# A change to a kernel

A Trainium2 kernel in raw Bass. Each change is traced through the code before it is run; then its result is given, and at the end why.

## The inputs

From the reference program:

~~~python
kernel_name = 'mk_prb_d1_jaxref_r8_f38f38'
_drawn_inputs = setup_inputs
def setup_inputs(seed: int=0):
    np.random.seed(seed)
    _w = jnp.asarray
    def _L0_attn_setup():
        import jax, jax.numpy as jnp
        import numpy as np
        B, L, D, H = (4, 512, 256, 16)
        HD = D // H
        EPS = 1e-09
        def phi(x):
            return jax.nn.elu(x) + 1.0
        key = jax.random.key(seed)
        k1, k2, k3 = jax.random.split(key, 3)
        x = jax.random.normal(k1, (B, L, D), dtype=jnp.float32)
        W_qkv = jax.random.normal(k2, (3 * D, D), dtype=jnp.float32) * D ** (-0.5)
        W_out = jax.random.normal(k3, (D, D), dtype=jnp.float32) * D ** (-0.5)
        return {'x': x, 'W_qkv': W_qkv, 'W_out': W_out}
    _L0_attn_in = _L0_attn_setup()
    def _L0_ffn_setup():
        import jax, jax.numpy as jnp
        import numpy as np
        HID = 256
        E = 8
        TOP_K = 2
        F = 176
        FS = 352
        SCALE = 2.5
        key = jax.random.key(seed)
        ks = jax.random.split(key, 8)
        s = 0.02
        return {'hidden_states': jax.random.normal(ks[0], (1, 256, HID), jnp.float32), 'w_router': jax.random.normal(ks[1], (HID, E), jnp.float32) * s, 'w_gate': jax.random.normal(ks[2], (E, HID, F), jnp.float32) * s, 'w_up': jax.random.normal(ks[3], (E, HID, F), jnp.float32) * s, 'w_down': jax.random.normal(ks[4], (E, F, HID), jnp.float32) * s, 'ws_gate': jax.random.normal(ks[5], (HID, FS), jnp.float32) * s, 'ws_up': jax.random.normal(ks[6], (HID, FS), jnp.float32) * s, 'ws_down': jax.random.normal(ks[7], (FS, HID), jnp.float32) * s}
    _L0_ffn_in = _L0_ffn_setup()
    _d = {'L0_attn_x': _L0_attn_in['x'], 'L0_attn_W_qkv': _L0_attn_in['W_qkv'], 'L0_attn_W_out': _L0_attn_in['W_out'], 'L0_ffn_w_router': _L0_ffn_in['w_router'], 'L0_ffn_w_gate': _L0_ffn_in['w_gate'], 'L0_ffn_w_up': _L0_ffn_in['w_up'], 'L0_ffn_w_down': _L0_ffn_in['w_down'], 'L0_ffn_ws_gate': _L0_ffn_in['ws_gate'], 'L0_ffn_ws_up': _L0_ffn_in['ws_up'], 'L0_ffn_ws_down': _L0_ffn_in['ws_down']}
    _x0 = _d['L0_attn_x']
    _d['L0_attn_x'] = jax.random.normal(jax.random.fold_in(jax.random.key(seed), 1), (4, 512, 256), dtype=_x0.dtype)
    del _x0
    return _d
def setup_inputs(seed=0):
    import zlib
    import numpy as np
    out = dict(_drawn_inputs(seed))
    spreads = {}
    factors = {'L0_ffn_ws_gate': 2.882,
     'L0_ffn_ws_up': 2.852,
     'L0_ffn_ws_down': 2.846,
     'L0_ffn_w_router': 8.432}
    for name, (base, spread) in spreads.items():
        noise = np.random.default_rng([zlib.crc32(name.encode()), seed]).standard_normal(out[name].shape)
        drawn = base * np.exp(spread * noise) if base else spread * noise
        out[name] = jnp.asarray(drawn.astype(out[name].dtype))
    for name, factor in factors.items():
        out[name] = (out[name] * factor).astype(out[name].dtype)
    return out
~~~

## The kernel

This version passes the check below. Parts that the changes do not touch are left out, as marked.

~~~python
from contextlib import ExitStack
import concourse.bass as bass
from concourse import mybir
F32 = mybir.dt.float32
F32R = mybir.dt.float32r
F16 = mybir.dt.float16
I32 = mybir.dt.int32
ALU = mybir.AluOpType
ACT = mybir.ActivationFunctionType
AX = mybir.AxisListType.X
EARLY = 3
P = 128
T = 2048
D = 256
KD = D // P
NT = T // P
GT = 512
NG = T // GT
TG = GT // P
E = 8
F = 176
FH = F // 2
FS = 352
SCH = [(0, 128), (128, 128), (256, 96)]
NS = 39
SCALE = 2.5
HD_SCALE = 0.25
EPS_LN = 1e-5
EPS_ATT = 1e-9
C_ID, C_TRI, C_DESC, C_RESET, C_THR, C_I40, C_I128, C_TOK, C_END = (
    0, 128, 256, 264, 392, 408, 448, 576, 608)
W_OUT = KD * 3 * D
W_SDN = KD * 2 * FS
W_COLS = W_SDN + 3 * D
EG = KD * 2 * F
ED = 2 * D
B_K, B_V, B_Q, B_PROJ, B_ROUTE = 0, 1, 2, 6, 7
L_OFF, R_OFF, T_OFF, TAB_OFF = 0, 128, 256, 384
W_EQ, W_EK, W_RQ, W_RK, W_NUM, W_P, W_KC, W_KVC, W_SLOTS = range(0, 18, 2)
UNITS = 2 * NG
CHUNKS = 3 * NG
WD = (0, W_OUT, W_OUT + KD * D)
WS = (0, W_SDN, W_SDN + 2 * D, W_COLS)
WS_ROWS = (P, P, SCH[2][1])
def wait_if(eng, s, n):
    if not (isinstance(n, int) and n <= 0):
        eng.wait_ge(s, n)
def proj_bank(n):
    return B_ROUTE if n in (5, 7) else B_PROJ
def build(nc, x, consts, wr, wqkv, wout, wsgu, wsdn_a, wsdn_b, egu, edn, out):
    xn_dram = nc.dram_tensor("xn_rows", (T, D), F32).ap()
    y_dram = nc.dram_tensor("y_rows", (NS * P, D), F32).ap()
    with ExitStack() as ctx:
        def sb(name, shape, dt):
            return ctx.enter_context(nc.sbuf_tensor(name, shape, dt))
        def sem(name):
            return ctx.enter_context(nc.semaphore(name))
        ps = ctx.enter_context(nc.psum_tensor("ps", [P, 8, 512], F32))
        x_acc = sb("x_acc", [P, NT, D], F32)
        xT_hi = sb("xT_hi", [P, KD, T], F32R)
        xT_lo = sb("xT_lo", [P, KD, T], F32R)
        w_hi = sb("w_hi", [P, W_COLS], F32R)
        w_lo = sb("w_lo", [P, W_COLS], F32R)
        wr_raw = sb("wr_raw", [P, KD * E], F32)
        wr_hi = sb("wr_hi", [P, KD * E], F32R)
        wr_lo = sb("wr_lo", [P, KD * E], F32R)
        eg_hi = sb("eg_hi", [P, E * EG], F32R)
        eg_lo = sb("eg_lo", [P, E * EG], F32R)
        ed_hi = sb("ed_hi", [FH, E * ED], F32R)
        ed_lo = sb("ed_lo", [FH, E * ED], F32R)
        e_raw = sb("e_raw", [P, EG + ED], F32)
        t_hi = sb("t_hi", [P, 4, GT], F32R)
        t_lo = sb("t_lo", [P, 4, GT], F32R)
        work = sb("work", [P, W_SLOTS, GT], F32)
        xg = sb("xg", [P, 4, D], F32)
        cst = sb("cst", [P, C_END], F32)
        ones = sb("ones", [P, P], F32)
        stats = sb("stats", [P, TG, 6], F32)
        mv = sb("mv", [P, NT, 2], F32)
        std = sb("std", [P, NT], F32)
        rz = sb("rz", [P, NT, E], F32)
        rp = sb("rp", [P, NT, E], F32)
        rc = sb("rc", [P, NT, E], F32)
        m1_mem = sb("m1", [P, NT * E], F32)
        m2 = sb("m2", [P, NT, E], F32)
        small = sb("small", [P, 8, NT], F32)
        wgt = sb("wgt", [P, 2, NT], F32)
        pm_i = sb("pm_i", [P, 2 * NT], I32)
# ... lines 89 to 101 left out
        stat_s, var_ready, std_ready, rstd_ready, xn_ready = (
            sem(n) for n in ("stat_s", "var_ready", "std_ready", "rstd_ready", "xn_ready"))
        tr_ready, xT_hi_ready, xT_lo_ready, logits_ready = (
            sem(n) for n in ("tr_ready", "xT_hi_ready", "xT_lo_ready", "logits_ready"))
        ones_ready, wr_hi_s, wr_lo_s = sem("ones_ready"), sem("wr_hi_s"), sem("wr_lo_s")
        wd_hi_s, wd_lo_s, ws_hi_s, ws_lo_s, e_hi_s, e_lo_s = (
            sem(n) for n in ("wd_hi_s", "wd_lo_s", "ws_hi_s", "ws_lo_s", "e_hi_s", "e_lo_s"))
        k_ready, v_ready, q_ready, k_act, q_act = (
            sem(n) for n in ("k_ready", "v_ready", "q_ready", "k_act", "q_act"))
        phik_s, kv_s, kc_s, kvc_s, phiq_s = (sem(n) for n in ("phik_s", "kv_s", "kc_s", "kvc_s", "phiq_s"))
        den_s, num_s, ln_s, rec_s, out_s, o_hi, o_lo = (
            sem(n) for n in ("den_s", "num_s", "ln_s", "rec_s", "out_s", "o_hi", "o_lo"))
        proj_ready, acc_done = sem("proj_ready"), sem("acc_done")
        rt, z_ready, ez_ready, mask_ready, prefix_ready = (
            sem(n) for n in ("rt", "z_ready", "ez_ready", "mask_ready", "prefix_ready"))
        hot_ready, hot_used, tab_ready, tok_ready, etab_ready, slots_ready = (
            sem(n) for n in ("hot_ready", "hot_used", "tab_ready", "tok_ready", "etab_ready", "slots_ready"))
        gathered = [sem(f"gathered{b}") for b in range(4)]
        xt_ready, xt_hi_s, xt_lo_s, gu_ready, silu_s, h_s = (
            sem(n) for n in ("xt_ready", "xt_hi_s", "xt_lo_s", "gu_ready", "silu_s", "h_s"))
        ht_ready, ht_hi_s, ht_lo_s, y_ready, y_copied = (
            sem(n) for n in ("ht_ready", "ht_hi_s", "ht_lo_s", "y_ready", "y_copied"))
        y_stored = [sem(f"y_stored{b}") for b in range(2)]
        g_ready, u_ready, s_silu, s_h, s_hi, s_lo, down_ready = (
            sem(n) for n in ("g_ready", "u_ready", "s_silu", "s_h", "s_hi", "s_lo", "down_ready"))
        y_in = [sem(f"y_in{b}") for b in range(4)]
        add1, add2, fin_s = sem("add1"), sem("add2"), sem("fin_s")
        o_lo_last = sem("o_lo_last")
        lg_ready, lg_copied = sem("lg_ready"), sem("lg_copied")
        def flat(i, n=1):
            return work[:, i:i + n, :].rearrange("p a b -> p (a b)")
        ws_raw = flat(0, 5)[:, 0:W_COLS]
        xn_rows = flat(W_NUM, 4).rearrange("p (i d) -> p i d", d=D)
        m1 = m1_mem[:].rearrange("p (t e) -> p t e", e=E)
        c16 = m1_mem[:].bitcast(F16)[:, 0:C_END - C_I40]
        hotj = hot_mem[:].rearrange("p (i n) -> p i n", n=NS)
        before_hot = hot_mem[:].bitcast(F32)
        tot = before_hot[:, 0:E * NT].rearrange("p (e t) -> p e t", e=E)
        etab_w = before_hot[0:1, E * NT:E * (NT + NS)].rearrange("p (j e) -> p j e", e=E)
        def raw_expert(e):
            if e % 2 == 0 or e == E - 1:
                return e_raw[:, 0:EG], e_raw[0:FH, EG:EG + ED]
            return xg[:].rearrange("p b d -> p (b d)")[:, 0:EG], work[0:FH, W_EQ + 1, :]
        wd_raw = flat(W_KC, 4)
        lg = work[0:E, W_RQ + 1:W_RK + 2:2, :]
        s_buf = work[:, W_KC, 0:2 * F].rearrange("p (b f) -> p b f", b=2)
        h_buf = work[:, W_KC + 1, 0:2 * F].rearrange("p (b f) -> p b f", b=2)
        y_buf = work[:, W_P, :].rearrange("p (b f) -> p b f", b=2)
        def xt(t, b):
            return t[:, 0, b * D:(b + 1) * D]
        def ht(t, b):
            return t[0:FH, 1, b * D:(b + 1) * D]
        yg = flat(W_KVC, 2).rearrange("p (b d) -> p b d", b=4)
        def s_ring(t, i):
            if i % 6 < 4:
                return t[:, i % 6, :]
            e = (eg_hi, eg_lo)[t is t_lo]
            return e[:, (i % 6 - 4) * GT:(i % 6 - 3) * GT]
        block = ctx.enter_context(nc.Block())
        @block.sync
        def _(sp):
            xv = x.rearrange("(t p) d -> p t d", p=P)
            ov = out.rearrange("(t p) d -> p t d", p=P)
            nv = xn_dram.rearrange("(t p) d -> p t d", p=P)
            yv = y_dram.rearrange("(t p) d -> p t d", p=P)
            for h in range(2):
                sp.dma_start(x_acc[:, 2 * h:2 * h + 2, :], xv[:, 2 * h:2 * h + 2, :]).then_inc(x_in[NG * h], 16)
            sp.dma_start(cst[:], consts).then_inc(cst_in, 16)
            sp.dma_start(wr_raw[:], wr).then_inc(wr_in, 16)
            for g in range(1, NG):
# ... lines 172 to 175 left out
            def expert(e):
                if e >= 2:
                    before = e - 2 if e < E - 1 else e - 1
                    sp.wait_ge(e_hi_s, 2 * before + 2)
                    sp.wait_ge(e_lo_s, 2 * before + 2)
                g, d = raw_expert(e)
                sp.dma_start(g, egu[:, e, :]).then_inc(e_in[e], 16)
                sp.dma_start(d, edn[:, e, :]).then_inc(e_in[e], 16)
            expert(0)
            expert(1)
# ... lines 186 to 191 left out
            for e in range(2, E):
                expert(e)
            sp.wait_ge(o_lo, UNITS - 3)
            sp.wait_ge(o_lo_last, 3)
            sp.dma_start(ws_raw[:, 0:W_SDN], wsgu).then_inc(ws_in, 16)
# ... lines 197 to 213 left out
        def _(pool):
            q = nc.gpsimd
            q.memset(ones[:], 1.0).then_inc(ones_ready, 1)
            q.memset(eps_col[:], EPS_ATT).then_inc(ones_ready, 1)
            def low(dst, raw, high, done):
                q.tensor_tensor(dst, raw, high.bitcast(F32), ALU.subtract).then_inc(done, 1)
            q.memset(etab[:], 0).then_inc(ones_ready, 1)
            pool.wait_ge(wr_hi_s, 1)
            low(wr_lo[:], wr_raw[:], wr_hi[:], wr_lo_s)
            def expert_low(u):
                pool.wait_ge(e_hi_s, 2 * u + 2)
                g, d = slice(u * EG, (u + 1) * EG), slice(u * ED, (u + 1) * ED)
                raw_g, raw_d = raw_expert(u)
                low(eg_lo[:, g], raw_g, eg_hi[:, g], e_lo_s)
                low(ed_lo[:, d], raw_d, ed_hi[:, d], e_lo_s)
            def gather(t):
                q.indirect_dma_start(
                    out=xg[:, t % 4, :], out_offset=None, in_=xn_dram,
                    in_offset=bass.IndirectOffsetOnAxis(ap=tok_i[:, t:t + 1], axis=0),
                ).then_inc(gathered[t % 4], 16)
            for h in range(2):
                pool.wait_ge(wd_hi_s, h + 1)
                low(w_lo[:, WD[h]:WD[h + 1]], wd_raw[:, WD[h]:WD[h + 1]], w_hi[:, WD[h]:WD[h + 1]], wd_lo_s)
            for e in range(EARLY):
                expert_low(e)
            def out_low(u):
                pool.wait_ge(o_hi, u + 1)
                low(t_lo[:, u % 4, :], work[:, W_NUM + u % 2, :], t_hi[:, u % 4, :], o_lo)
            for u in range(UNITS):
                c = u % 2
                if 2 <= u < UNITS - 1:
                    out_low(u - 2)
                if u == 0:
                    pool.wait_ge(xn_out, 16 * NG)
                pool.wait_ge(phiq_s, u + 1)
                pool.wait_ge(kc_s, u + 1)
                if u >= 2:
                    pool.wait_ge(out_s, u - 1)
                q.tensor_tensor(work[:, W_P + c, :], work[:, W_RQ + c, :], work[:, W_KC + c, :],
                                ALU.mult).then_inc(den_s, 1)
                if u == UNITS - 1:
                    break
                pool.wait_ge(kvc_s, u + 1)
                if u >= 2:
                    pool.wait_ge(o_lo, u - 1)
                q.tensor_tensor(work[:, W_NUM + c, :], work[:, W_RQ + c, :], work[:, W_KVC + c, :],
                                ALU.mult).then_inc(num_s, 1)
                if u + EARLY < E:
                    expert_low(u + EARLY)
                if u == UNITS - 2:
                    pool.wait_ge(tok_ready, 1)
                    pool.wait_ge(xn_out, 16 * NG)
                    gather(0)
                    gather(1)
            gather(2)
            gather(3)
            def shared_low(h):
                n = WS_ROWS[h]
                pool.wait_ge(ws_hi_s, h + 1)
                low(w_lo[0:n, WS[h]:WS[h + 1]], ws_raw[0:n, WS[h]:WS[h + 1]], w_hi[0:n, WS[h]:WS[h + 1]], ws_lo_s)
            for t in range(4, NS):
                pool.wait_ge(xt_ready, t - 3)
                gather(t)
                if 8 <= t < 11:
                    shared_low(t - 8)
            for b in range(2):
                pool.wait_ge(y_stored[b], 16 * ((NS + 1 - b) // 2))
            for i in range(NT):
                for k in range(2):
                    b = (2 * i + k) % 4
                    if i >= 2:
                        pool.wait_ge((add1, add2)[k], i - 1)
                    q.indirect_dma_start(
                        out=yg[:, b, :], out_offset=None, in_=y_dram,
                        in_offset=bass.IndirectOffsetOnAxis(ap=slot_i[:, k * NT + i:k * NT + i + 1], axis=0),
                    ).then_inc(y_in[b], 16)
        @block.scalar
        def _(act):
            a = nc.scalar
            def high(dst, raw, done):
                a.activation(dst, raw, ACT.Copy).then_inc(done, 1)
            def sqrt(g):
                act.wait_ge(var_ready, g + 1)
                a.activation(std[:, g * TG:(g + 1) * TG], mv[:, g * TG:(g + 1) * TG, 1],
                             ACT.Sqrt).then_inc(std_ready, 1)
            def xT_high(g):
                for k in range(KD):
                    act.wait_ge(tr_ready, 2 * g + k + 1)
                    high(xT_hi[:, k, g * GT:(g + 1) * GT], ps[:, 3 + (2 * g + k) % 3, :], xT_hi_ready)
            def logits_copy(g):
                act.wait_ge(lg_ready, g + 1)
                if g >= 2:
                    act.wait_ge(logits_ready, g - 1)
                a.activation(lg[:, g % 2, :], ps[0:E, B_PROJ, :], ACT.Copy).then_inc(lg_copied, 1)
            def expert_high(e):
                g, d = slice(e * EG, (e + 1) * EG), slice(e * ED, (e + 1) * ED)
                act.wait_ge(e_in[e], 32)
                raw_g, raw_d = raw_expert(e)
                high(eg_hi[:, g], raw_g, e_hi_s)
                high(ed_hi[:, d], raw_d, e_hi_s)
            def k_parts(u):
                c, b = u % 2, 3 * (u % 2)
                act.wait_ge(k_ready, u + 1)
                if u >= 2:
                    act.wait_ge(kvc_s, u - 1)
                a.activation(work[:, W_EK + c, :], ps[:, b + B_K, :], ACT.Exp)
                a.activation(work[:, W_RK + c, :], ps[:, b + B_K, :], ACT.Relu).then_inc(k_act, 1)
            def q_parts(u):
                c, b = u % 2, 3 * (u % 2)
                act.wait_ge(q_ready, u + 1)
                if u >= 1:
                    act.wait_ge(phiq_s, u)
                if u >= 2:
                    act.wait_ge(num_s, u - 1)
                a.activation(work[:, W_EQ, :], ps[:, b + B_Q, :], ACT.Exp)
                a.activation(work[:, W_RQ + c, :], ps[:, b + B_Q, :], ACT.Relu).then_inc(q_act, 1)
            def dense_high(h):
                high(w_hi[:, WD[h]:WD[h + 1]], wd_raw[:, WD[h]:WD[h + 1]], wd_hi_s)
# ... lines 332 to 351 left out
            def reciprocal(u):
                d = work[:, W_P + u % 2, :]
                act.wait_ge(den_s, u + 1)
                a.activation(d, d, ACT.Ln, bias=eps_col[:, 0:1]).then_inc(ln_s, 1)
                act.wait_ge(ln_s, u + 1)
                a.activation(d, d, ACT.Exp, scale=-1.0).then_inc(rec_s, 1)
            def out_high(u):
                act.wait_ge(out_s, u + 1)
                if u >= 4:
                    act.wait_ge(proj_ready, 2 * ((u - 4) // 2 + 1))
                high(t_hi[:, u % 4, :], work[:, W_NUM + u % 2, :], o_hi)
            act.wait_ge(ones_ready, 3)
            logits_copy(3)
# ... lines 365 to 367 left out
            expert_high(2)
            for u in range(UNITS + 1):
                if 1 <= u < UNITS:
                    k_parts(u)
                if u >= 2:
                    out_high(u - 2)
                if 1 <= u < UNITS:
                    q_parts(u)
                if 1 <= u:
                    reciprocal(u - 1)
                if u + EARLY < E:
                    expert_high(u + EARLY)
            def shared_high():
                act.wait_ge(proj_ready, 2 * NG)
                act.wait_ge(ws_in, 48)
                for h in range(3):
                    n = WS_ROWS[h]
                    high(w_hi[0:n, WS[h]:WS[h + 1]], ws_raw[0:n, WS[h]:WS[h + 1]], ws_hi_s)
            def h_high(t, b):
                act.wait_ge(ht_ready, t + 1)
                wait_if(act, y_ready, t - 1)
                high(ht(t_hi, b), ps[0:FH, 4 + b, 0:D], ht_hi_s)
            def x_high(t, b):
                act.wait_ge(xt_ready, t + 1)
                wait_if(act, gu_ready, t - 1)
                high(xt(t_hi, b), ps[:, b, 0:D], xt_hi_s)
            def silu(t, b):
                act.wait_ge(gu_ready, t + 1)
                wait_if(act, h_s, t - 1)
                a.activation(s_buf[:, b, :], ps[:, 2 + b, 0:F], ACT.Silu).then_inc(silu_s, 1)
            def y_copy(t, b, stored):
                act.wait_ge(y_ready, t + 1)
                wait_if(act, y_stored[b], stored)
                a.activation(y_buf[:, b, :], ps[:, 6 + b, 0:D], ACT.Copy).then_inc(y_copied, 1)
            def r_step(j, b, first=False, behind=True, ahead=True):
                t = j * 2 + b
                if ahead:
                    x_high(t + 1, 1 - b)
                silu(t, b)
                if not first:
                    h_high(t - 1, 1 - b)
                if behind:
                    y_copy(t - 2, b, (j - 1) * 16)
            a.preload_act_table(ACT.Silu)
            act.wait_ge(proj_ready, 6)
            x_high(0, 0)
            out_high(UNITS - 1)
            r_step(0, 0, first=True, behind=False)
            r_step(0, 1, behind=False)
            shared_high()
# ... lines 418 to 423 left out
            def s_high(i):
                n = SCH[i % 3][1]
                act.wait_ge(s_h, i + 1)
                if i < 6:
                    act.wait_ge(y_ready, NS)
                else:
                    act.wait_ge(down_ready, 2 * ((i - 6) // 3 + 1))
                high(s_ring(t_hi, i)[0:n], work[0:n, 2 + i % 2, :], s_hi)
            act.wait_ge(ws_lo_s, 3)
            for i in range(CHUNKS):
                n = SCH[i % 3][1]
                act.wait_ge(g_ready, i + 1)
                if i >= 2:
                    act.wait_ge(s_h, i - 1)
                a.activation(work[0:n, i % 2, :], ps[0:n, 2 * (i % 2), :], ACT.Silu).then_inc(s_silu, 1)
                if i == 0:
                    y_copy(NS - 1, 0, 16 * (NS // 2))
# ... lines 441 to 444 left out
        def _(dve):
            v = nc.vector
            def low(dst, full, high, done):
                v.tensor_tensor(dst, full, high.bitcast(F32), ALU.subtract).then_inc(done, 1)
            def row_stats(g):
                dve.wait_ge(x_in[g], 16)
# ... lines 451 to 462 left out
            def normed(g):
                dve.wait_ge(std_ready, g + 1)
                r = std[:, g * TG:(g + 1) * TG]
                v.reciprocal(r, r).then_inc(rstd_ready, 1)
                dve.wait_ge(rstd_ready, g + 1)
                if g >= 2:
                    dve.wait_ge(xn_out, 16 * (g - 1))
                    dve.wait_ge(tr_ready, 2 * (g - 1))
                for i in range(g * TG, (g + 1) * TG):
                    v.tensor_scalar(xn_rows[:, i % 8, :], x_acc[:, i, :], mv[:, i, 0:1], std[:, i:i + 1],
                                    ALU.subtract, ALU.mult).then_inc(xn_ready, 1)
            def xT_low(g):
                for k in range(KD):
                    dve.wait_ge(xT_hi_ready, 2 * g + k + 1)
                    cols = slice(g * GT, (g + 1) * GT)
                    low(xT_lo[:, k, cols], ps[:, 3 + (2 * g + k) % 3, :], xT_hi[:, k, cols], xT_lo_ready)
# ... lines 479 to 490 left out
            n_rt = [0]
            def link(ins, wait=True):
                n_rt[0] += 1
                ins.then_inc(rt, 1)
                if wait:
                    dve.wait_ge(rt, n_rt[0])
            def over_e(ap):
                return ap.unsqueeze(2).broadcast_to([P, NT, E])
# ... lines 499 to 501 left out
            def route_logits():
                dve.wait_ge(logits_ready, NG)
                link(v.tensor_reduce(mx, logits, AX, ALU.max))
                v.tensor_tensor(rz[:], logits, over_e(mx), ALU.subtract).then_inc(z_ready, 1)
            def first_max(mask, top):
                link(v.tensor_reduce(top, rp[:], AX, ALU.max))
                link(v.tensor_tensor(rc[:], rp[:], over_e(top), ALU.is_equal))
                link(v.tensor_tensor(rc[:], rc[:], desc, ALU.mult))
                link(v.tensor_reduce(c1, rc[:], AX, ALU.max))
                link(v.tensor_tensor(mask, rc[:], over_e(c1), ALU.is_equal))
            def route_top2():
                dve.wait_ge(ez_ready, 1)
                link(v.tensor_reduce(sm, rz[:], AX, ALU.add))
                link(v.reciprocal(sm, sm))
                link(v.tensor_tensor(rp[:], rz[:], over_e(sm), ALU.mult))
                dve.wait_ge(cst_in, 16)
                first_max(m1[:], p1)
                link(v.scalar_tensor_tensor(out=rp[:], in0=m1[:], scalar=-2.0, in1=rp[:],
                                            op0=ALU.mult, op1=ALU.add))
                first_max(m2[:], p2)
                v.tensor_tensor(rz[:], m1[:], m2[:], ALU.add).then_inc(mask_ready, 1)
            def route_weights():
                link(v.tensor_tensor(ws, p1, p2, ALU.add))
                link(v.reciprocal(ws, ws))
                for k, pk in enumerate((p1, p2)):
                    link(v.scalar_tensor_tensor(out=wgt[:, k, :], in0=pk, scalar=SCALE, in1=ws,
                                                op0=ALU.mult, op1=ALU.mult))
            def route_slots():
# ... lines 530 to 537 left out
                link(v.tensor_tensor(tot[:, :, 0:NT], cum[:, :, NT - 1:NT].broadcast_to([P, E, NT]), thr, ALU.is_gt))
                link(v.tensor_reduce(small[:, 6, 0:E], tot[:, :, 0:NT], AX, ALU.add), wait=False)
                link(v.tensor_tensor(rp[:].rearrange("p t e -> p (t e)"), rp[:].rearrange("p t e -> p (t e)"),
                                     rc[:].rearrange("p t e -> p (t e)"), ALU.subtract))
# ... lines 542 to 548 left out
                for k, m in enumerate((m1, m2)):
                    link(v.tensor_tensor(m[:], m[:], rc[:], ALU.mult), wait=k == 1)
                for k, m in enumerate((m1, m2)):
                    link(v.tensor_reduce(slot[:, k * NT:(k + 1) * NT], m[:], AX, ALU.add), wait=k == 1)
                v.tensor_copy(slot_i[:], slot[:]).then_inc(slots_ready, 1)
                dve.wait_ge(slots_ready, 1)
                link(v.tensor_scalar(pm_i[:], slot_i[:], P - 1, None, ALU.bitwise_and), wait=False)
                j40 = cst[0:1, C_I40:C_I40 + NS].unsqueeze(2).broadcast_to([1, NS, E])
                ends = small[0:1, 6, E:2 * E].unsqueeze(1).broadcast_to([1, NS, E])
                link(v.tensor_tensor(etab_w[:], j40, ends, ALU.is_ge))
                link(v.tensor_copy(pm[:], pm_i[:]), wait=False)
                link(v.tensor_reduce(etab_f[:], etab_w[:], AX, ALU.add))
                link(v.tensor_tensor(jm[:], slot[:], pm[:], ALU.subtract))
                link(v.tensor_scalar(jm[:], jm[:], 1.0 / P, None, ALU.mult), wait=False)
                v.tensor_scalar(etab[:, 2:NS + 2], etab_f[:], float(E - 1), None, ALU.min).then_inc(etab_ready, 1)
            hotp = xg[:].rearrange("p b d -> p (b d)").bitcast(F16).rearrange("p (i s) -> p i s", s=P)
# ... lines 565 to 577 left out
            def route_table():
                dve.wait_ge(hot_used, 2)
                v.tensor_copy(tok_i[:], ps[:, B_ROUTE, TAB_OFF:TAB_OFF + NS]).then_inc(tok_ready, 1)
            def keys(u):
# ... lines 582 to 588 left out
                dve.wait_ge(v_ready, u + 1)
                v.tensor_tensor(ek, rk, ps[:, b + B_V, :], ALU.mult).then_inc(kv_s, 1)
                if u >= 2:
                    dve.wait_ge(den_s, u - 1)
                else:
                    dve.wait_ge(wd_lo_s, 2)
# ... lines 595 to 602 left out
            def queries(u):
                c = u % 2
                rq = work[:, W_RQ + c, :]
                dve.wait_ge(q_act, u + 1)
                v.scalar_tensor_tensor(out=rq, in0=work[:, W_EQ, :], scalar=1.0, in1=rq, op0=ALU.min,
                                       op1=ALU.add).then_inc(phiq_s, 1)
            def divided(u):
                n = work[:, W_NUM + u % 2, :]
                dve.wait_ge(rec_s, u + 1)
                dve.wait_ge(num_s, u + 1)
                v.tensor_tensor(n, n, work[:, W_P + u % 2, :], ALU.mult).then_inc(out_s, 1)
            def out_low(u):
                dve.wait_ge(o_hi, u + 1)
                low(t_lo[:, u % 4, :], work[:, W_NUM + u % 2, :], t_hi[:, u % 4, :], o_lo_last)
            def add_proj(n):
                dve.wait_ge(proj_ready, n + 1)
                two = x_acc[:, 2 * n:2 * n + 2, :].rearrange("p a b -> p (a b)")
                v.scalar_tensor_tensor(out=two, in0=ps[:, proj_bank(n), :], scalar=HD_SCALE, in1=two, op0=ALU.mult,
                                       op1=ALU.add).then_inc(acc_done, 1)
# ... lines 622 to 625 left out
            for u in range(UNITS):
# ... lines 627 to 630 left out
                if 1 <= u:
                    queries(u)
                if u == UNITS - 1:
                    out_low(u - 2)
                if 1 <= u:
                    divided(u - 1)
                if u == UNITS - 1:
                    dve.wait_ge(phiq_s, UNITS)
                    dve.wait_ge(kvc_s, UNITS)
                    dve.wait_ge(o_lo_last, 1)
                    v.tensor_tensor(work[:, W_NUM + 1, :], work[:, W_RQ + 1, :], work[:, W_KVC + 1, :],
                                    ALU.mult).then_inc(num_s, 1)
                if u == 0:
                    route_top2()
                if u == 2:
                    route_slots()
                if u == 3:
                    route_hot(0)
                if u == 4:
                    route_hot(1)
                if u == 6:
                    route_table()
            def h_low(t, b):
                dve.wait_ge(ht_hi_s, t + 1)
                low(ht(t_lo, b), ps[0:FH, 4 + b, 0:D], ht(t_hi, b), ht_lo_s)
            def x_low(t, b):
                dve.wait_ge(xt_hi_s, t + 1)
                low(xt(t_lo, b), ps[:, b, 0:D], xt(t_hi, b), xt_lo_s)
            def hidden(t, b):
                dve.wait_ge(silu_s, t + 1)
                wait_if(dve, ht_ready, t - 1)
                v.tensor_tensor(h_buf[:, b, :], s_buf[:, b, :], ps[:, 2 + b, F:2 * F], ALU.mult).then_inc(h_s, 1)
            def r_step(j, b, first=False, behind=True, ahead=True):
                t = j * 2 + b
                if ahead:
                    x_low(t + 1, 1 - b)
                hidden(t, b)
                if not first:
                    h_low(t - 1, 1 - b)
            out_low(UNITS - 2)
            add_proj(4)
            divided(UNITS - 1)
            add_proj(5)
            x_low(0, 0)
            out_low(UNITS - 1)
            r_step(0, 0, first=True, behind=False)
            r_step(0, 1, behind=False)
            for n in range(6, 8):
                add_proj(n)
            route_weights()
            with dve.Fori(1, NS // 2) as j:
                for b in range(2):
                    r_step(j, b)
            r_step(NS // 2, 0, ahead=False)
            h_low(NS - 1, 0)
            def s_hidden(i):
                n = SCH[i % 3][1]
                dve.wait_ge(s_silu, i + 1)
                dve.wait_ge(u_ready, i + 1)
                if i >= 2:
                    dve.wait_ge(s_lo, i - 1)
                v.tensor_tensor(work[0:n, 2 + i % 2, :], work[0:n, i % 2, :], ps[0:n, 2 * (i % 2) + 1, :],
                                ALU.mult).then_inc(s_h, 1)
            def s_low(i):
                n = SCH[i % 3][1]
                dve.wait_ge(s_hi, i + 1)
                low(s_ring(t_lo, i)[0:n], work[0:n, 2 + i % 2, :], s_ring(t_hi, i)[0:n], s_lo)
            def add_routed(i):
                for k in range(2):
                    b = (2 * i + k) % 4
                    dve.wait_ge(y_in[b], 16 * (i // 2 + 1))
                    if k:
                        dve.wait_ge(add1, i + 1)
                    v.scalar_tensor_tensor(out=x_acc[:, i, :], in0=yg[:, b, :], scalar=wgt[:, k, i:i + 1],
                                           in1=x_acc[:, i, :], op0=ALU.mult,
                                           op1=ALU.add).then_inc((add1, add2)[k], 1)
            def add_shared(n):
                dve.wait_ge(down_ready, n + 1)
                dve.wait_ge(add2, 2 * n + 2)
                two = x_acc[:, 2 * n:2 * n + 2, :].rearrange("p a b -> p (a b)")
                g, h = n // 2, n % 2
                v.tensor_tensor(two, two, ps[:, 4 + 2 * (g % 2) + h, :], ALU.add).then_inc(fin_s, 1)
# ... lines 713 to 727 left out
        def _(pe):
            t_ = nc.tensor
            def three(out_ap, ws_, xs_, start, stop):
                t_.matmul(out_ap, ws_[0], xs_[0], start=start, stop=False)
                t_.matmul(out_ap, ws_[0], xs_[1], start=False, stop=False)
                return t_.matmul(out_ap, ws_[1], xs_[0], start=False, stop=stop)
            def rows_to_columns(g):
                for k in range(KD):
                    if 2 * g + k >= 3:
                        pe.wait_ge(xT_lo_ready, 2 * g + k - 2)
                    for i in range(TG):
                        if k == 0:
                            pe.wait_ge(xn_ready, g * TG + i + 1)
                        mm = t_.transpose(ps[:, 3 + (2 * g + k) % 3, i * P:(i + 1) * P],
                                          xn_rows[:, (g * TG + i) % 8, k * P:(k + 1) * P], cst[:, C_ID:C_ID + P])
                    mm.then_inc(tr_ready, 1)
            def logits(g):
                pe.wait_ge(xT_lo_ready, 2 * g + 2)
                if g:
                    pe.wait_ge(lg_copied, g)
                cols = slice(g * GT, (g + 1) * GT)
                for k in range(KD):
                    e8 = slice(k * E, (k + 1) * E)
                    mm = three(ps[0:E, B_PROJ, :], (wr_hi[:, e8], wr_lo[:, e8]),
                               (xT_hi[:, k, cols], xT_lo[:, k, cols]), k == 0, k == KD - 1)
                mm.then_inc(lg_ready, 1)
            def logits_to_rows(g):
                pe.wait_ge(lg_copied, g + 1)
                for i in range(TG):
                    t = g * TG + i
                    mm = t_.transpose(ps[:, B_ROUTE, L_OFF + t * E:L_OFF + (t + 1) * E],
                                      lg[:, g % 2, i * P:(i + 1) * P], cst[0:E, C_ID:C_ID + E])
                mm.then_inc(logits_ready, 1)
            pe.wait_ge(cst_in, 16)
            def qkv(u, parts=("k", "v", "q")):
                g, c, b = u // 2, u % 2, 3 * (u % 2)
                cols = slice(g * GT, (g + 1) * GT)
                for name in parts:
# ... lines 766 to 769 left out
                    for k in range(KD):
                        w = slice(k * 3 * D + (part + c) * P, k * 3 * D + (part + c + 1) * P)
                        mm = three(ps[:, b + bank, :], (w_hi[:, w], w_lo[:, w]),
                                   (xT_hi[:, k, cols], xT_lo[:, k, cols]), k == 0, k == KD - 1)
                    mm.then_inc(done, 1)
            def project(n):
                g = n // 2
                pe.wait_ge(o_lo, min(2 * g + 2, UNITS - 3))
                if g >= 2:
                    pe.wait_ge(o_lo_last, 2 * g - 3)
                pe.wait_ge(wd_lo_s, 2)
                if n == 5:
                    pe.wait_ge(tok_ready, 1)
                elif n:
                    pe.wait_ge(acc_done, n - n // 6)
                for i in range(2):
                    cols = slice((2 * (n % 2) + i) * P, (2 * (n % 2) + i + 1) * P)
                    for c in range(KD):
                        s = (2 * g + c) % 4
                        w = slice(W_OUT + c * D, W_OUT + (c + 1) * D)
                        mm = three(ps[:, proj_bank(n), i * D:(i + 1) * D], (t_hi[:, s, cols], t_lo[:, s, cols]),
                                   (w_hi[:, w], w_lo[:, w]), c == 0, c == KD - 1)
                mm.then_inc(proj_ready, 1)
            def prefix():
                pe.wait_ge(mask_ready, 1)
                pe.wait_ge(ones_ready, 3)
                mask = rz[:].rearrange("p t e -> p (t e)")
                t_.matmul(ps[:, B_ROUTE, R_OFF:R_OFF + NT * E], cst[:, C_TRI:C_TRI + P], mask, start=True, stop=True)
                t_.matmul(ps[:, B_ROUTE, T_OFF:T_OFF + NT * E], ones[:], mask, start=True,
                          stop=True).then_inc(prefix_ready, 1)
            def table(k):
                hotp = xg[:].rearrange("p b d -> p (b d)").bitcast(F16).rearrange("p (i s) -> p i s", s=P)
                pe.wait_ge(hot_ready, k + 1)
                for i in range(NT):
                    mm = t_.matmul(ps[:, B_ROUTE, TAB_OFF:TAB_OFF + NS], hotp[:, i, :], hotj[:, k * NT + i, :],
                                   start=(k == 0 and i == 0), stop=(k == 1 and i == NT - 1))
                mm.then_inc(hot_used, 1)
            rows_to_columns(0)
            rows_to_columns(1)
# ... lines 809 to 835 left out
                    project(u - 4)
            def x_turn(t, b4, count):
                b = b4 % 2
                pe.wait_ge(gathered[b4], count)
                for k in range(KD):
                    mm = t_.transpose(ps[:, b, k * P:(k + 1) * P], xg[:, b4, k * P:(k + 1) * P],
                                      cst[:, C_ID:C_ID + P])
                mm.then_inc(xt_ready, 1)
            def gate_up(t, b, e):
                pe.wait_ge(xt_lo_s, t + 1)
                for k in range(KD):
                    w = bass.ds(e * EG + k * 2 * F, 2 * F)
                    xs = slice(b * D + k * P, b * D + (k + 1) * P)
                    mm = three(ps[:, 2 + b, 0:2 * F], (t_hi[:, 0, xs], t_lo[:, 0, xs]),
                               (eg_hi[:, w], eg_lo[:, w]), k == 0, k == KD - 1)
                mm.then_inc(gu_ready, 1)
            def h_turn(t, b):
                pe.wait_ge(h_s, t + 1)
                for k in range(2):
                    mm = t_.transpose(ps[0:FH, 4 + b, k * P:(k + 1) * P], h_buf[:, b, k * FH:(k + 1) * FH],
                                      cst[:, C_ID:C_ID + P])
                mm.then_inc(ht_ready, 1)
            def down(t, b, e):
                pe.wait_ge(ht_lo_s, t + 1)
                for k in range(2):
                    w = bass.ds(e * ED + k * D, D)
                    hs = slice(b * D + k * P, b * D + (k + 1) * P)
                    mm = three(ps[:, 6 + b, 0:D], (t_hi[0:FH, 1, hs], t_lo[0:FH, 1, hs]),
                               (ed_hi[:, w], ed_lo[:, w]), k == 0, k == 1)
                mm.then_inc(y_ready, 1)
            def experts_of(j, n=4):
                return nc.values_load_multi_w_load_instructions(
                    etab[0:1, bass.ds(j * 4, n + 2)], engines=[pe.engine], min_val=0, max_val=E - 1,
                    skip_runtime_bounds_check_because="a count of experts, capped at E - 1 when it was made")[1]
            def r_turn(j, n=4, first=False, last=False):
                e = experts_of(j, n)
                for b in range(n):
                    t = j * 4 + b
                    if not (last and b == n - 1):
                        x_turn(t + 1, (b + 1) % 4, (j + 1) * 16 if b < 3 else (j + 2) * 16)
                    gate_up(t, b % 2, e[b + 2])
                    if not (first and b == 0):
                        h_turn(t - 1, (b + 1) % 2)
                    if first and b == 1:
                        project(6)
                        project(7)
                        pe.wait_ge(acc_done, 8)
                    if not (first and b < 2):
                        down(t - 2, b % 2, e[b])
                return e[n:]
            pe.wait_ge(kv_s, UNITS)
            pe.wait_ge(q_act, UNITS)
            x_turn(0, 0, 16)
            project(4)
            project(5)
            pe.wait_ge(etab_ready, 1)
            pe.wait_ge(e_lo_s, 2 * E)
            r_turn(0, first=True)
            with pe.Fori(1, NS // 4) as j:
                r_turn(j)
            e_last = r_turn(NS // 4, n=NS % 4, last=True)
            def s_gate_up(i):
                g, (m0, n) = i // 3, SCH[i % 3]
                cols = slice(g * GT, (g + 1) * GT)
                for half, done in ((0, g_ready), (1, u_ready)):
                    if i >= 2:
                        pe.wait_ge((s_silu, s_h)[half], i - 1)
                    for k in range(KD):
                        w = slice(k * 2 * FS + half * FS + m0, k * 2 * FS + half * FS + m0 + n)
                        mm = three(ps[0:n, 2 * (i % 2) + half, :], (w_hi[:, w], w_lo[:, w]),
                                   (xT_hi[:, k, cols], xT_lo[:, k, cols]), k == 0, k == KD - 1)
                    mm.then_inc(done, 1)
            def s_down(g):
                pe.wait_ge(s_lo, 3 * g + 3)
                for h in range(2):
                    if g >= 2:
                        pe.wait_ge(fin_s, 2 * (g - 2) + h + 1)
                    for i in range(2):
                        cols = slice((2 * h + i) * P, (2 * h + i + 1) * P)
                        for m, (_, n) in enumerate(SCH):
                            w = slice(W_SDN + m * D, W_SDN + (m + 1) * D)
                            mm = three(ps[:, 4 + 2 * (g % 2) + h, i * D:(i + 1) * D],
                                       (s_ring(t_hi, 3 * g + m)[0:n, cols], s_ring(t_lo, 3 * g + m)[0:n, cols]),
                                       (w_hi[0:n, w], w_lo[0:n, w]), m == 0, m == 2)
                    mm.then_inc(down_ready, 1)
            down(NS - 2, (NS - 2) % 2, e_last[0])
            h_turn(NS - 1, (NS - 1) % 2)
# ... lines 923 to 933 left out
def constants():
    import numpy as np
    c = np.zeros((P, C_END), np.float32)
    p = np.arange(P)
    c[:, C_ID:C_ID + P] = np.eye(P)
    c[:, C_TRI:C_TRI + P] = p[:, None] < p[None, :]
    c[:, C_DESC:C_DESC + E] = E - np.arange(E)
    c[:, C_RESET:C_RESET + E * NT] = (np.arange(E * NT) % NT) != 0
    c[:, C_THR:C_THR + NT] = P * np.arange(NT)
    c[:, C_I40:C_I40 + NS] = np.arange(NS)
    c[:, C_I128:C_I128 + P] = p
    c[:, C_TOK:C_TOK + 2 * NT] = p[:, None] + P * (np.arange(2 * NT) % NT)
    return c
def laid_out(a):
    import numpy as np
    def rows(w, k):
        return w.reshape(k, w.shape[0] // k, w.shape[1]).transpose(1, 0, 2).reshape(w.shape[0] // k, -1)
    gu = np.concatenate([a["L0_ffn_w_gate"], a["L0_ffn_w_up"]], axis=2)
    sgu = np.concatenate([a["L0_ffn_ws_gate"], a["L0_ffn_ws_up"]], axis=1)
    sdn = a["L0_ffn_ws_down"]
    return {
        "x": a["L0_attn_x"].reshape(T, D),
        "consts": constants(),
        "wr": rows(a["L0_ffn_w_router"], KD),
        "wqkv": rows(a["L0_attn_W_qkv"].T, KD),
        "wout": rows(a["L0_attn_W_out"].T, KD),
        "wsgu": rows(sgu, KD),
        "wsdn_a": rows(sdn[0:2 * P], 2),
        "wsdn_b": sdn[2 * P:],
        "egu": gu.reshape(E, KD, P, 2 * F).transpose(2, 0, 1, 3).reshape(P, E, EG),
        "edn": a["L0_ffn_w_down"].reshape(E, 2, FH, D).transpose(2, 0, 1, 3).reshape(FH, E, ED),
    }
def kernel(**inputs):
    import numpy as np
    import concourse.bacc as bacc
    from concourse.bass_utils import run_bass_kernel_spmd
    nc = bacc.Bacc("TRN2", target_bir_lowering=False, num_devices=1)
    arrays = {n: np.ascontiguousarray(v) for n, v in laid_out({k: np.asarray(v) for k, v in inputs.items()}).items()}
    args = [nc.dram_tensor(n, v.shape, F32, kind="ExternalInput").ap() for n, v in arrays.items()]
    out = nc.dram_tensor("out", (T, D), F32, kind="ExternalOutput").ap()
    build(nc, *args, out)
    r = run_bass_kernel_spmd(nc, [arrays], core_ids=[0])
    return r.results[0]["out"].reshape(4, T // 4, D)
~~~

## The check

Each version is built for the chip and then run in the instruction-level simulator with its race detector on. The run must end, and the outputs must be finite and agree with the reference within bounds. A version can fail by a data race, a semaphore race, a deadlock, NaN or inf, wrong values, a read of memory that it has not written, or a refusal by the build. The simulator fills memory that was never written with NaN and refuses most reads of bytes that still belong to an earlier tile.

## Change 1, to the kernel above

~~~diff
--- before.py
+++ after.py
@@ -19,7 +19,8 @@
 TG = GT // P
 E = 8
 F = 176
-FH = F // 2
+FB = F - P
+HP = P + P // 2
 FS = 352
 SCH = [(0, 128), (128, 128), (256, 96)]
 NS = 39
@@ -66,8 +67,8 @@
         wr_lo = sb("wr_lo", [P, KD * E], F32R)
         eg_hi = sb("eg_hi", [P, E * EG], F32R)
         eg_lo = sb("eg_lo", [P, E * EG], F32R)
-        ed_hi = sb("ed_hi", [FH, E * ED], F32R)
-        ed_lo = sb("ed_lo", [FH, E * ED], F32R)
+        ed_hi = sb("ed_hi", [P, E * ED], F32R)
+        ed_lo = sb("ed_lo", [P, E * ED], F32R)
         e_raw = sb("e_raw", [P, EG + ED], F32)
         t_hi = sb("t_hi", [P, 4, GT], F32R)
         t_lo = sb("t_lo", [P, 4, GT], F32R)
@@ -127,6 +128,7 @@
         y_in = [sem(f"y_in{b}") for b in range(4)]
         add1, add2, fin_s = sem("add1"), sem("add2"), sem("fin_s")
         o_lo_last = sem("o_lo_last")
+        pad_ready = sem("pad_ready")
         lg_ready, lg_copied = sem("lg_ready"), sem("lg_copied")
         def flat(i, n=1):
             return work[:, i:i + n, :].rearrange("p a b -> p (a b)")
@@ -140,17 +142,17 @@
         etab_w = before_hot[0:1, E * NT:E * (NT + NS)].rearrange("p (j e) -> p j e", e=E)
         def raw_expert(e):
             if e % 2 == 0 or e == E - 1:
-                return e_raw[:, 0:EG], e_raw[0:FH, EG:EG + ED]
-            return xg[:].rearrange("p b d -> p (b d)")[:, 0:EG], work[0:FH, W_EQ + 1, :]
+                return e_raw[:, 0:EG], e_raw[:, EG:EG + ED]
+            return xg[:].rearrange("p b d -> p (b d)")[:, 0:EG], work[:, W_EQ + 1, :]
         wd_raw = flat(W_KC, 4)
         lg = work[0:E, W_RQ + 1:W_RK + 2:2, :]
         s_buf = work[:, W_KC, 0:2 * F].rearrange("p (b f) -> p b f", b=2)
-        h_buf = work[:, W_KC + 1, 0:2 * F].rearrange("p (b f) -> p b f", b=2)
+        h_buf = work[:, W_KC + 1, 0:2 * HP].rearrange("p (b f) -> p b f", b=2)
         y_buf = work[:, W_P, :].rearrange("p (b f) -> p b f", b=2)
         def xt(t, b):
             return t[:, 0, b * D:(b + 1) * D]
         def ht(t, b):
-            return t[0:FH, 1, b * D:(b + 1) * D]
+            return t[:, 1, b * D:(b + 1) * D]
         yg = flat(W_KVC, 2).rearrange("p (b d) -> p b d", b=4)
         def s_ring(t, i):
             if i % 6 < 4:
@@ -265,6 +267,8 @@
                     pool.wait_ge(xn_out, 16 * NG)
                     gather(0)
                     gather(1)
+            pool.wait_ge(den_s, UNITS)
+            q.memset(h_buf[:, :, F:HP], 0.0).then_inc(pad_ready, 1)
             gather(2)
             gather(3)
             def shared_low(h):
@@ -386,7 +390,7 @@
             def h_high(t, b):
                 act.wait_ge(ht_ready, t + 1)
                 wait_if(act, y_ready, t - 1)
-                high(ht(t_hi, b), ps[0:FH, 4 + b, 0:D], ht_hi_s)
+                high(ht(t_hi, b), ps[:, 4 + b, 0:D], ht_hi_s)
             def x_high(t, b):
                 act.wait_ge(xt_ready, t + 1)
                 wait_if(act, gu_ready, t - 1)
@@ -652,14 +656,16 @@
                     route_table()
             def h_low(t, b):
                 dve.wait_ge(ht_hi_s, t + 1)
-                low(ht(t_lo, b), ps[0:FH, 4 + b, 0:D], ht(t_hi, b), ht_lo_s)
+                v.tensor_tensor(ht(t_lo, b)[:, 0:P], ps[:, 4 + b, 0:P], ht(t_hi, b)[:, 0:P].bitcast(F32), ALU.subtract)
+                second = ht(t_hi, b)[P // 2:P, P:2 * P]
+                low(second, ps[P // 2:P, 4 + b, P:2 * P], second, ht_lo_s)
             def x_low(t, b):
                 dve.wait_ge(xt_hi_s, t + 1)
                 low(xt(t_lo, b), ps[:, b, 0:D], xt(t_hi, b), xt_lo_s)
             def hidden(t, b):
                 dve.wait_ge(silu_s, t + 1)
                 wait_if(dve, ht_ready, t - 1)
-                v.tensor_tensor(h_buf[:, b, :], s_buf[:, b, :], ps[:, 2 + b, F:2 * F], ALU.mult).then_inc(h_s, 1)
+                v.tensor_tensor(h_buf[:, b, 0:F], s_buf[:, b, :], ps[:, 2 + b, F:2 * F], ALU.mult).then_inc(h_s, 1)
             def r_step(j, b, first=False, behind=True, ahead=True):
                 t = j * 2 + b
                 if ahead:
@@ -851,18 +857,17 @@
                 mm.then_inc(gu_ready, 1)
             def h_turn(t, b):
                 pe.wait_ge(h_s, t + 1)
-                for k in range(2):
-                    mm = t_.transpose(ps[0:FH, 4 + b, k * P:(k + 1) * P], h_buf[:, b, k * FH:(k + 1) * FH],
-                                      cst[:, C_ID:C_ID + P])
-                mm.then_inc(ht_ready, 1)
+                t_.transpose(ps[:, 4 + b, 0:P], h_buf[:, b, 0:P], cst[:, C_ID:C_ID + P])
+                twice = h_buf[:, b, P:HP].unsqueeze(1).broadcast_to([P, 2, P // 2])
+                t_.transpose(ps[:, 4 + b, P:2 * P], twice, cst[:, C_ID:C_ID + P]).then_inc(ht_ready, 1)
             def down(t, b, e):
                 pe.wait_ge(ht_lo_s, t + 1)
-                for k in range(2):
-                    w = bass.ds(e * ED + k * D, D)
-                    hs = slice(b * D + k * P, b * D + (k + 1) * P)
-                    mm = three(ps[:, 6 + b, 0:D], (t_hi[0:FH, 1, hs], t_lo[0:FH, 1, hs]),
-                               (ed_hi[:, w], ed_lo[:, w]), k == 0, k == 1)
-                mm.then_inc(y_ready, 1)
+                w, w2 = bass.ds(e * ED, D), bass.ds(e * ED + D, D)
+                y, first, second = ps[:, 6 + b, 0:D], slice(b * D, b * D + P), slice(b * D + P, (b + 1) * D)
+                three(y, (t_hi[:, 1, first], t_lo[:, 1, first]), (ed_hi[:, w], ed_lo[:, w]), True, False)
+                t_.matmul(y, t_hi[:, 1, second], ed_hi[:, w2], start=False, stop=False)
+                t_.matmul(y, t_hi[0:P // 2, 1, second], ed_lo[0:P // 2, w2], start=False,
+                          stop=True).then_inc(y_ready, 1)
             def experts_of(j, n=4):
                 return nc.values_load_multi_w_load_instructions(
                     etab[0:1, bass.ds(j * 4, n + 2)], engines=[pe.engine], min_val=0, max_val=E - 1,
@@ -890,6 +895,7 @@
             project(5)
             pe.wait_ge(etab_ready, 1)
             pe.wait_ge(e_lo_s, 2 * E)
+            pe.wait_ge(pad_ready, 1)
             r_turn(0, first=True)
             with pe.Fori(1, NS // 4) as j:
                 r_turn(j)
@@ -951,6 +957,10 @@
     gu = np.concatenate([a["L0_ffn_w_gate"], a["L0_ffn_w_up"]], axis=2)
     sgu = np.concatenate([a["L0_ffn_ws_gate"], a["L0_ffn_ws_up"]], axis=1)
     sdn = a["L0_ffn_ws_down"]
+    down = np.zeros((E, 2, P, D), np.float32)
+    down[:, 0] = a["L0_ffn_w_down"][:, 0:P]
+    for h in range(2):
+        down[:, 1, h * P // 2:h * P // 2 + FB] = a["L0_ffn_w_down"][:, P:]
     return {
         "x": a["L0_attn_x"].reshape(T, D),
         "consts": constants(),
@@ -961,7 +971,7 @@
         "wsdn_a": rows(sdn[0:2 * P], 2),
         "wsdn_b": sdn[2 * P:],
         "egu": gu.reshape(E, KD, P, 2 * F).transpose(2, 0, 1, 3).reshape(P, E, EG),
-        "edn": a["L0_ffn_w_down"].reshape(E, 2, FH, D).transpose(2, 0, 1, 3).reshape(FH, E, ED),
+        "edn": down.transpose(2, 0, 1, 3).reshape(P, E, ED),
     }
 def kernel(**inputs):
     import numpy as np
~~~

### Trace

1. The diff, in order.
 - Constants: `FH` (88) goes; `FB = 48` and `HP = 192` come.
 - `ed_hi`/`ed_lo` grow from 88 to 128 rows.
 - A new semaphore, `pad_ready`.
 - `raw_expert`'s down parts cover 128 rows of `e_raw` or of work slot 1.
 - `h_buf` becomes slot 13, columns 0:384, two blocks of 192; `ht` has 128 rows.
 - Pool: `wait_ge(den_s, UNITS)` and a memset of `h_buf[:, :, F:HP]`.
 - ACT: `h_high` reads 128 rows of bank 4+b.
 - DVE: `h_low` becomes two subtractions, the second in place in `t_hi` rows 64:128; `hidden` writes columns 0:F.
 - PE: `h_turn` transposes 128 columns, then a broadcast 64-column block; `down` has five matmuls instead of six; a `pad_ready` wait precedes `r_turn(0)`.
 - Host: `edn` is padded to `(E, 2, P, D)`.

2. Does the algebra hold? The host puts w_down rows 0:128 in block 0. In block 1, `h * P // 2` gives 0 and 64, so rows 128:176 land at 0:48 and again at 64:112, with zeros elsewhere. The transpose to `transpose(2, 0, 1, 3)` has shape (128, 8, 2, 256), reshaped to (128, 8, 512), and `egu[:, e, :]`'s companion `edn[:, e, :]` is [128, 512], matching `e_raw[:, EG:EG + ED]` (704:1216) and work slot 1 (512 columns). On chip, `twice` has columns 128:192 two times, so PSUM rows 0:64 and 64:128 of columns 128:256 both hold h[128:176] and 16 pads. `high` rounds all of it; the in-place subtraction then makes rows 64:128 the low part. `t_hi` second against `ed_hi[:, w2]` gives hi·hi plus lo·hi, and the 64-row matmul against `ed_lo` gives hi·lo. Those are the three products `three` gave before. Nothing is lost or counted twice: rows 64:128 of `ed_lo` are left out of the last matmul.

3. Are the pads defined? Columns 176:192 and 368:384 of slot 13 held kc values, which are finite but not zero; the memset makes them zero, and the weight rows facing them (48:64, 112:128) are zero as well. `hidden` writes 0:176 and 192:368 and never touches them, so one memset lasts for all 39 tiles.

4. Does the memset collide with kc of unit 7, which is in slot 13? Its reader is Pool's own `work[:, W_RQ + c, :], work[:, W_KC + c, :]` at u = 7, which increments `den_s` to 8. The memset waits for `den_s` 8, which only Pool increments, so that read has completed. The write of kc came before `kc_s` 8, which the same iteration waited for. Part of `keys` is left out, so any other reader of slot 13 there cannot be seen. Toward the later users: PE waits `pad_ready` before `r_turn(0)`, hence before `gate_up(0)`; `gu_ready` leads to `silu_s`, and that to `hidden(0)`. So the first DVE write of `h_buf` and the first PE read of the pad are both behind the memset.

5. Can the new waits deadlock? Pool reaches the memset after den of u = 7, needing `phiq_s` 8, `kc_s` 8 and `out_s` 6. `queries(7)` needs `q_act` 8, and PE's qkv work for it comes before PE's own `wait_ge(q_act, UNITS)`, ahead of the pad wait. `out_s` 6 comes from `divided(5)` at DVE's u = 6. PE between has `x_turn(0, 0, 16)` (gather(0) was issued at Pool's u = 6) and projects 4 and 5, neither needing Pool past the memset. `gather(2)` and `gather(3)` come just after it, and `x_turn(2)` is in `r_turn(0)`. No cycle shows.

6. Is the first subtraction in `h_low` published? It carries no `then_inc`; the second gives `ht_lo_s`. The Trainium skill's Vector engine page says an instruction whose input starts in another quadrant than the last read of that memory is held until every earlier Vector instruction has finished. The first starts at partition 0 and the second at 64, in PSUM and in SBUF, so the second starts after the first has finished. `q_parts` has the same form on ACT, with an Exp without an increment before a Relu with one. PE's `wait_ge(ht_lo_s, t + 1)` therefore covers both.

7. Is the second subtraction legal? Inputs are PSUM rows 64:128 and SBUF rows 64:128: one PSUM tensor, one SBUF tensor, so the two-SBUF-quadrants hang does not apply. Output equals `in1` element for element, with fp32 at one element per cycle, so in place is safe. Output dtype is F32R, as `t_lo` was.

8. Does overwriting `t_hi` race with ACT? `high` for tile t waits `ht_ready` t+1 and `y_ready` t−1. Take t = 0: no `y_ready` wait; `t_hi` slot 1 was last read by project(5), which PE issues before `h_turn(0)`, and matmuls complete in order, so `ht_ready` 1 covers it. Take t = 10, b = 0: `y_ready` 9 means `down(8)` ended, and it had waited `ht_lo_s` 9, after the in-place write for tile 8. At t = 38: `y_ready` 37 means `down(36)`. After that `s_high` writes the ring only after `y_ready` 39.

9. Is `t_lo` columns 128:256 of each block read while no longer written? `down` uses `t_lo[:, 1, first]` only, so stale halves go unread.

10. PSUM bank 4+b now takes 128 rows. For tile 0, bank 4 held V of unit 7, whose read is behind `kv_s` 8; bank 5's Q is behind `q_act` 8. For tile t+2, `h_turn` waits `h_s` t+3, and DVE issues `hidden(t+2)` after both `h_low(t)` subtractions, which read the bank. `s_down(0)` waits `s_lo` 3, after `h_low(38)` on DVE. Rows 88:128 gain no unordered user.

11. Slot 1 rows 88:128 as raw space: rows 0:88 over all 512 columns were already in use on the same schedule. `ws_raw` covers slots 0:5, and SP loads it after expert(7)'s wait `e_hi_s`/`e_lo_s` 14, which covers expert 5.

12. Is `down`'s accumulation sound? Start is on the first matmul only and stop on the 64-row one. All output is [128, 256] in bank 6+b. K = 64 starts at row 0, and `s_down` already mixes K = 128 and K = 96 in one group. The register offset `e*ED + D` reaches at most 7·512+256, plus 256 = 4096, the width.

13. Is `twice` acceptable? It is a [128, 2, 64] operand with a zero step, 128 elements per partition; the partition is dim 0 and later dims are element steps, which the skill's SBUF page allows for a compute operand. Output is 128 rows by 128 columns of fp32. Whether the builder's transpose takes a three-dimensional input the printed lines do not show; nothing printed forbids it. Remaining uses of `FH` in printed lines are all replaced.

14. Space: row counts below 128 reserve all partitions anyway, so `ed_*` costs nothing more.

15. Weighing: no fault follows from the printed lines. The riskiest access is PE's read of `t_hi` second, half written by ACT and half by DVE in place; `pe.wait_ge(ht_lo_s, t + 1)` closes it, with `y_ready` closing the reuse. The residual doubt is the builder's view of the broadcast transpose input. The forecast is a pass.

Verdict before the run: it passes the check (chance of passing: 80 in 100).

### Result

The version was refused by the build.

~~~text
AssertionError: matmul: the stationary operand (lhsT) lowers to [[8192, 128], [0, 2], [1, 64]], which must be a [K, M] pattern with exactly one free dimension (got 3 dims including the partition dim); slice or rearrange lhsT so its free dims merge (the compiler back end: "RHS AP can only have one free dimension")
  line 733, in build: @block.tensor
  line 899, in _: r_turn(0, first=True)
  line 883, in r_turn: h_turn(t - 1, (b + 1) % 2)
  line 862, in h_turn: t_.transpose(ps[:, 4 + b, P:2 * P], twice, cst[:, C_ID:C_ID + P]).then_inc(ht_ready, 1)
~~~

## Trying a fix

Step 13 left open whether the builder's transpose takes `twice`. The message answers: the stationary operand lowers to [[8192, 128], [0, 2], [1, 64]], whose zero-step repeat cannot merge with the 64 columns into one free dimension. A repair has to supply 128 contiguous columns per partition that already hold the block and its copy. `h_buf` can hold them at a width of 256.

~~~diff
--- before.py
+++ after.py
@@ -21,5 +21,5 @@
 F = 176
 FB = F - P
-HP = P + P // 2
+HP = 2 * P
 FS = 352
 SCH = [(0, 128), (128, 128), (256, 96)]
@@ -666,5 +666,9 @@
                 dve.wait_ge(silu_s, t + 1)
                 wait_if(dve, ht_ready, t - 1)
-                v.tensor_tensor(h_buf[:, b, 0:F], s_buf[:, b, :], ps[:, 2 + b, F:2 * F], ALU.mult).then_inc(h_s, 1)
+                v.tensor_tensor(h_buf[:, b, 0:P], s_buf[:, b, 0:P], ps[:, 2 + b, F:F + P], ALU.mult)
+                twice = h_buf[:, b, P:HP].rearrange("p (r f) -> p r f", r=2)[:, :, 0:FB]
+                v.tensor_tensor(twice, s_buf[:, b, P:F].unsqueeze(1).broadcast_to([P, 2, FB]),
+                                ps[:, 2 + b, F + P:2 * F].unsqueeze(1).broadcast_to([P, 2, FB]),
+                                ALU.mult).then_inc(h_s, 1)
             def r_step(j, b, first=False, behind=True, ahead=True):
                 t = j * 2 + b
@@ -859,6 +863,5 @@
                 pe.wait_ge(h_s, t + 1)
                 t_.transpose(ps[:, 4 + b, 0:P], h_buf[:, b, 0:P], cst[:, C_ID:C_ID + P])
-                twice = h_buf[:, b, P:HP].unsqueeze(1).broadcast_to([P, 2, P // 2])
-                t_.transpose(ps[:, 4 + b, P:2 * P], twice, cst[:, C_ID:C_ID + P]).then_inc(ht_ready, 1)
+                t_.transpose(ps[:, 4 + b, P:2 * P], h_buf[:, b, P:HP], cst[:, C_ID:C_ID + P]).then_inc(ht_ready, 1)
             def down(t, b, e):
                 pe.wait_ge(ht_lo_s, t + 1)
~~~

`hidden` writes the 48 columns at 128 and at 192, so the transpose reads 128 contiguous columns. The memset of `F:HP` zeroes 176:256 in both blocks; `pad_ready` orders it before the first write, and 176:192 and 240:256 stay zero. Two blocks of 256 fill slot 13's 512 columns. The new risk is that only the second multiplication increments `h_s`, as `h_low` already does with `ht_lo_s`. A fault hidden behind the build error is the larger doubt. Chance of passing: 77 in 100.

The patched version passed the check.

The run confirms the cause and the patch together: the build accepts the plain slice `h_buf[:, b, P:HP]`, and the patched version, which was not run on a chip, passes the simulated check. The patch cures the fault. The five matmuls of `down` and the in-place low part stay; the cost is a second Vector multiplication in `hidden` for each tile. The widened memset and the two-part `hidden` were not tested apart. A repair did not have to supply 128 contiguous columns, as the text before the patch says: 128 columns at one uniform step, or two transposes of the 64-column block into PSUM rows 0:64 and 64:128, would also give each stationary operand one free dimension. Neither was run.

## Why change 1 failed

The rule that decides is the message's, here for a transpose without DoubleRow: a stationary operand must lower to exactly one free dimension once the free dims that can merge have merged. It reaches a transpose because the Trainium skill's TensorE page gives that as `out = in.T @ identity`, with the data as one operand of a matmul. Before the change, `h_turn` transposed plain slices, `h_buf[:, b, k * FH:(k + 1) * FH]`, each a single run.

On a chip. The build refuses this version, so no program exists and nothing reaches a chip.

The trace in hindsight. Step 13 went wrong. It found the operand, "a [128, 2, 64] operand with a zero step", then let it through with "nothing printed forbids it"; step 15 kept it as the residual doubt and still forecast a pass. The SBUF page's rule that later dims are element steps says how a compute operand addresses memory; step 13 read it as permission for several free dimensions on the stationary side.

Every stationary operand whose slice is printed in the passing kernel is a single run, such as `t_hi[:, s, cols]`, `w_hi[:, w]`, `hotp[:, i, :]` and `xg[:, b4, k * P:(k + 1) * P]`. Among the printed lines, the change was the first to offer one whose free dimensions cannot merge.

Step 6 leaned partly on `q_parts` having the same form, which the passing kernel shows to be accepted; the held-instruction rule it cites for starts at partitions 0 and 64 is the Vector engine page's account of the chip, and the patched version keeps that `h_low`. That rule does not cover the patched `hidden`, whose two multiplications both start at partition 0; for them only the simulated check is shown. Step 3's conclusion that one memset lasts also holds for the patched version, whose pads are 176:192 and 240:256 of each block.

To carry over. When a transpose or matmul takes a sliced, broadcast or rearranged view as its stationary operand, write out the view's [step, count] pairs and check that the free dimensions merge into one; a zero-step repeat of a longer run does not.
